# A change to a kernel

A Trainium2 kernel in raw Bass. Each change is traced through the code before it is run; then its result is given, and at the end why.

## The inputs

From the reference program:

~~~python
kernel_name = 'mk_early_fusion_d1_tok_img1024_r4_94a5b7'
~~~

The reference program's inputs, by name, type and shape:

~~~text
x: float32 [64, 3, 96, 96]
txt: float32 [64, 77, 256]
L0_tok_W: float32 [256, 768]
L0_tok_b: float32 [256]
L0_tok_cls_token: float32 [1, 1, 256]
L0_tok_pos_enc: float32 [1, 37, 256]
L0_attn_Wq: float32 [256, 256]
L0_attn_bq: float32 [256]
L0_attn_Wk: float32 [256, 256]
L0_attn_bk: float32 [256]
L0_attn_Wv: float32 [256, 256]
L0_attn_bv: float32 [256]
L0_attn_Wo: float32 [256, 256]
L0_attn_bo: float32 [256]
L0_ffn_gate_w: float32 [8, 256]
L0_ffn_w_gate: float32 [8, 128, 256]
L0_ffn_w_up: float32 [8, 128, 256]
L0_ffn_w_down: float32 [8, 256, 128]
~~~

## The kernel

This version passes the check below. Parts that the changes do not touch are left out, as marked.

~~~python
from contextlib import ExitStack
import numpy as np
import concourse.bass as bass
from concourse import mybir
F32 = mybir.dt.float32
F32R = mybir.dt.float32r
BF16 = mybir.dt.bfloat16
I32 = mybir.dt.int32
U32 = mybir.dt.uint32
ALU = mybir.AluOpType
ACT = mybir.ActivationFunctionType
AX_X = mybir.AxisListType.X
P = 128
IMAGES = 64
PAIRS = IMAGES // 2
PATCHES = 36
CLS_AT = PATCHES
TXT = 77
TOK = PATCHES + 1 + TXT
TOKENS = IMAGES * TOK
D = 256
KC = D // P
FEAT = 768
FC = FEAT // P
# ... lines 25 to 31 stand in the diff
ROW = D + 4
MEAN, GAIN, ID = D, D + 1, D + 2
GROUP = 2
QW = GROUP * 2 * TOK
PT = IMAGES * PATCHES // P
POS_TILES = 9
SEL_W = P + PATCHES + 1
POS_N, POS_LOW = PATCHES + 3, 64
POS_K = POS_LOW + 48
TILES = (TOKENS + EXPERTS * (P - 1)) // P
# ... lines 42 to 49 left out
CONSTS = {
    "c_ident": (P, P), "c_earlier": (TOK, TOK), "c_mask": (P, KVW), "c_weight8": (TOK, EXPERTS),
    "c_region": (P, 2 * EXPERTS), "c_regcol": (EXPERTS, 1), "c_tri": (EXPERTS, ENDS_W), "c_gap": (EXPERTS, ENDS_W),
    "c_before": (EXPERTS, EXPERTS),
}
CONST_W = sum(w for _, w in CONSTS.values())
SLOT_W = EARLY_TILES * EXPERTS + EARLY_TILES
ROW_SETS = [range(0, 1), range(1, 2), range(2, 3), range(3, 4), range(4, 6), *(range(n, min(n + 3, 32)) for n in range(6, 32, 3))]
KGW = D + EXPERTS
RANK_AT, EARLY_AT = KC * KVW, 320
# ... lines 60 to 65 stand in the diff
class Turn:
    def __init__(self, m, c, unroll=4):
        self.m, self.c, self.unroll, self.fixed = m, c, unroll, isinstance(m, int)
        self.n = unroll * m + c
    def __add__(self, k):
        return Turn(self.m, self.c + k, self.unroll)
    def __sub__(self, k):
        return Turn(self.m, self.c - k, self.unroll)
    def had(self, back):
        return not self.fixed or self.n - back >= 0
    def within(self, count):
        return not self.fixed or 0 <= self.n < count
# ... lines 78 to 83 left out
def build(nc, x, txt, w_tok, pos, wq, bq, wkgv, wo, wo_rows, bias, drop, bias_kv, bo_col, wgu_in, wdown_in, ids, consts, slots, out):
    scratch = nc.dram_tensor("sorted_rows", (EXPERTS * REGION + P, ROW), F32, kind="Internal").ap()
    with ExitStack() as ctx:
        def sb(name, shape, dt=F32, at=ctx):
            return at.enter_context(nc.sbuf_tensor(name, shape, dt))
        def parts(name, shape, at=ctx):
# ... lines 90 to 106 left out
        ones_bf = sb("ones_bf", [P, TOK], BF16)
# ... lines 108 to 113 left out
        con, at = {}, 0
# ... lines 115 to 117 left out
        ident, mask = con["c_ident"], con["c_mask"]
# ... lines 119 to 123 left out
        stats1 = sb("stats1", [TOK, 2, 6])
# ... lines 125 to 150 left out
            w_tok_hi, w_tok_lo = parts("w_tok", [P, FC, D], room)
            bias_s = sb("bias_s", [BIAS_R, KGW], at=room)
            drop_s = sb("drop_s", [P, DROP_W], at=room)
            bias_kv_s = sb("bias_kv_s", [1, 2 * D], at=room)
            bo_s = sb("bo_s", [P, KC, BIAS_R], at=room)
            average = sb("average", [P, P], at=room)
        with ExitStack() as room:
            q_exp = sb("q_exp", [P, QW], at=room)
            q_relu = sb("q_relu", [P, QW], at=room)
            qT = sb("qT", [P, 2, KC, QW], at=room)
# ... lines 161 to 168 stand in the diff
            attnT_hi, attnT_lo = parts("attnT", [P, KC, 2 * TOK], room)
            rows = sb("rows", [TOK, 4, 2, ROW], at=room)
            stats2 = sb("stats2", [TOK, 2, 6], at=room)
            mv2 = sb("mv2", [TOK, 4, 2, 2], at=room)
            ve2 = sb("ve2", [TOK, 2], at=room)
            rstd2 = sb("rstd2", [TOK, 4, 2], at=room)
            mean_neg = sb("mean_neg", [TOK, 4, 2], at=room)
            ratio = sb("ratio", [TOK, 2], at=room)
            logits = sb("logits", [TOK, 2, 2, EXPERTS], at=room)
            top = sb("top", [TOK, 2, 2], at=room)
# ... lines 179 to 192 left out
        staging = rows_all[:, TILES // 2:, :].rearrange("p t w -> p (t w)")
        X_UNIT = FC * P
        sizes = [4 * X_UNIT, FC * D, KC * (KGW + D), KC * D, KC * KGW, KC * D]
        starts = [sum(sizes[:n]) for n in range(len(sizes) + 1)]
        assert starts[-1] <= staging.shape[1]
        x_in, w_tok_raw, wkgv_raw, wq_raw, wo_raw, wo_rows_s = (staging[:, a:b] for a, b in zip(starts, starts[1:]))
        wkgv_k, wq_k = wkgv_raw.rearrange("p (k w) -> p k w", k=KC), wq_raw.rearrange("p (k w) -> p k w", k=KC)
        wo_gate = wo_raw.rearrange("p (k w) -> p k w", k=KC)[:, :, D:]
        b_kg = ps("b_kg", [P, 2, 512])
        b_v = ps("b_v", [P, 512])
# ... lines 203 to 208 stand in the diff
        def down_bank(m):
            return (b_w, b_att)[m.slot(2)][:, 1, 0:DUO * D]
        gate_mean, wo_gates, bo_gate = b_v[:, 0:EXPERTS], b_v[:, EXPERTS:3 * EXPERTS], b_v[0:BIAS_R, 3 * EXPERTS:4 * EXPERTS]
        def turn_attn_bank(p):
            return b_t if p < PAIRS - 1 else b_att[:, 0, :]
        def out_banks(p):
            return b_w if p < PAIRS - 1 else b_att
        def rank_bank(p):
            return b_att[0:TOK, int(p == PAIRS - 3), RANK_AT:RANK_AT + 2 * EXPERTS]
        early_held, early_ends = b_att[0:EXPERTS, 0, EARLY_AT:EARLY_AT + 1], b_att[0:1, 0, EARLY_AT:EARLY_AT + ENDS_W]
        early_before = b_att[0:EXPERTS, 0, EARLY_AT + 32:EARLY_AT + 33]
        region_ends, region_end = b_att[0:1, 1, RANK_AT:RANK_AT + EXPERTS], b_att[0:EXPERTS, 1, EARLY_AT:EARLY_AT + 1]
        tile_ends = b_att[0:1, 1, EARLY_AT + 32:EARLY_AT + 32 + ENDS_W]
# ... lines 222 to 236 left out
        s_prep = sem("s_prep")
# ... lines 238 to 254 left out
        stats1_done = sem("stats1_done")
        mv1_ready = sem("mv1_ready")
        rstd1_step = sem("rstd1_step")
# ... lines 258 to 260 left out
        xnT_lo_ready = sem("xnT_lo_ready")
# ... lines 262 to 267 left out
        v_ready = sem("v_ready")
# ... lines 269 to 277 left out
        attnT_lo_ready = sem("attnT_lo_ready")
# ... lines 279 to 329 left out
        def straight(steps, step):
            for i in steps:
                step(Turn(0, i))
# ... lines 333 to 356 left out
        def pos_bank(n):
            return (b_w[:, 0, :], b_w[:, 1, :], b_t[:, :], b_v[:, :], b_kg[:, 1, :])[n]
        def patch_bank(t):
            bank = (b_att, b_kg)[(t.c // 2) % 2]
# ... lines 361 to 363 left out
        def _(sp):
# ... lines 365 to 390 left out
            def cls_rows(n):
                half = slice(n * IMAGES // 2, (n + 1) * IMAGES // 2)
                sp.dma_start(rows_all[CLS_AT:CLS_AT + 1, half, 0:D],
                             cls_row[:].rearrange("p (a d) -> p a d", a=1).to_broadcast([1, IMAGES // 2, D])
# ... lines 395 to 464 left out
            sp.wait_ge(s_prep, 1)
# ... lines 466 to 483 left out
        def _(pool):
            G = nc.gpsimd
            def rstd1_of(p):
                k = p % 8
                pool.wait_ge(s_prep, 1)
                pool.wait_ge(mv1_ready, p + 1)
                if p >= 1:
                    pool.wait_ge(rstd1_step, 5 * p)
                if p >= 8:
                    pool.wait_ge(logits_ready, p - 7)
                G.tensor_scalar(ve1[:, 0, :], mv1[:, p % 2, :, 1], LN_EPS, None, ALU.add).then_inc(rstd1_step, 1)
                G.tensor_scalar(ve1[:, 1, :], mv1[:, p % 2, :, 0], -1.0, None, ALU.mult).then_inc(rstd1_step, 1)
                pool.wait_ge(rstd1_step, 5 * p + 2)
                G.tensor_tensor(rstd1[:, k, :], ve1[:, 0, :], half_neg[0:TOK, :], ALU.pow).then_inc(rstd1_step, 1)
                pool.wait_ge(rstd1_step, 5 * p + 3)
                G.tensor_tensor(shift1[:, k, :], ve1[:, 1, :], rstd1[:, k, :], ALU.mult).then_inc(rstd1_step, 1)
                G.tensor_tensor(spread1[:, k, :], ve1[:, 0, :], rstd1[:, k, :], ALU.mult).then_inc(rstd1_step, 1)
# ... lines 501 to 530 left out
            def scatter(p):
# ... lines 532 to 538 left out
                pool.wait_ge(place_ready, p + 1)
                G.tensor_copy(place[:, k, :], place_f[:, k, :]).then_inc(field_step, 1)
                pool.wait_ge(field_step, 4 * p + 4)
                for b in range(2):
                    G.indirect_dma_start(
                        out=scratch[0:EXPERTS * REGION, :],
                        out_offset=bass.IndirectOffsetOnAxis(ap=place[:, k, b:b + 1], axis=0),
                        in_=rows[:, k, b, :], in_offset=None).then_inc(scattered[k], 16)
            def step(i):
                if 0 <= i - 3:
# ... lines 549 to 556 stand in the diff
            done = [0]
            def bias_link(ins):
                ins.then_inc(bias_step, 1)
                done[0] += 1
                pool.wait_ge(bias_step, done[0])
            def bias_parts(columns):
                for r, first in enumerate(BIAS_ROWS):
                    below = slice(first, BIAS_R)
                    whole, part = bias_s[below, columns], bias_bf[below, columns]
                    bias_link(G.tensor_copy(part, whole))
# ... lines 567 to 569 left out
            def drop_first(weights, columns):
                width = columns.stop - columns.start
                return G.tensor_tensor(weights, weights, drop_s[:, columns].rearrange("p (k w) -> p k w", k=1).to_broadcast([P, KC, width]),
# ... lines 573 to 575 left out
            pool.wait_ge(s_bias, 16 * len(BIAS_ROWS))
            bias_parts(slice(0, D))
            pool.wait_ge(s_weights, 16 * WEIGHT_DMAS)
            drop_first(wkgv_k[:, :, D:KGW], slice(D, KGW)).then_inc(dropped, 1)
            drop_first(wkgv_k[:, :, 0:D], slice(0, D)).then_inc(dropped, 1)
            drop_first(wkgv_k[:, :, KGW:], slice(KGW, KGW + D)).then_inc(dropped, 1)
            pool.wait_ge(dropped, 2)
            G.tensor_scalar(wkgv_k[0:1, 0, 0:D], bias_kv_s[:, 0:D], 1.0, None, ALU.add).then_inc(dropped, 1)
            pool.wait_ge(dropped, 4)
            G.tensor_copy(wkgv_k[0:1, 0, KGW:], bias_kv_s[:, D:]).then_inc(dropped, 1)
# ... lines 586 to 591 stand in the diff
            pool.wait_ge(s_const, 16 * CONST_DMAS)
            pool.wait_ge(s_posb, 1)
            pool.wait_ge(patches_ready, PT)
            for i in range(PAIRS + 1):
                step(i)
            count_chosen(PAIRS - 2)
            scatter(PAIRS - 3)
            count_chosen(PAIRS - 1)
            rstd2_of(PAIRS - 2)
            top_value(PAIRS - 2)
# ... lines 602 to 605 left out
            def duo_step(j):
                if (j - 1).within(DUOS):
                    m = j - 1
                    pool.wait_ge(result_ready, m.upto())
                    for t in tiles_of(m):
                        k = t.slot(RESULT_RING)
                        G.indirect_dma_start(
                            out=out, out_offset=bass.IndirectOffsetOnAxis(ap=rows_all[:, t.n, ID:ID + 1].bitcast(I32), axis=0),
# ... lines 614 to 617 left out
        def _(act):
            S = nc.scalar
            def unit(u):
# ... lines 621 to 624 left out
                S.copy(xp_hi[:, u.slot(X_RING)].rearrange("p f n -> p (f n)"), x_in[:, k * X_UNIT:(k + 1) * X_UNIT]).then_inc(x_hi_ready, 1)
            def turned(bank=b_t):
                return bank[:, 0:4 * TOK].rearrange("p (k t) -> p k t", k=KC)
            def attention_high(p):
# ... lines 629 to 631 left out
                S.copy(attnT_hi[:], turned(turn_attn_bank(p))).then_inc(attnT_hi_ready, 1)
            def tanh(p):
# ... lines 634 to 636 left out
                S.activation(tanh_top[:, p % 2, :], top_n[:, p % 2, :], ACT.Tanh, scale=0.5).then_inc(tanh_ready, 1)
            def centred(p):
                act.wait_ge(rstd2_step, 5 * p + 2)
                for b in range(2):
                    last = S.activation(rows[:, p % 4, b, 0:D], rows[:, p % 4, b, 0:D], ACT.Identity,
                                        bias=mean_neg[:, p % 4, b:b + 1])
                last.then_inc(centred_ready, 1)
            def normalised(p):
                act.wait_ge(rstd1_step, 5 * p + 5)
                if p >= 1:
                    act.wait_ge(turn_done, p)
                for b in range(2):
                    last = S.activation(xn[:, b, 1:], rows_all[0:TOK, 2 * p + b, 1:D], ACT.Identity,
                                        bias=shift1[:, p % 8, b:b + 1], scale=rstd1[:, p % 8, b:b + 1])
                last.then_inc(xn_ready, 1)
            def keys(p):
                act.wait_ge(kg_done, p + 1)
                if p >= 4:
                    act.wait_ge(logits_ready, p - 3)
                S.copy(gate_part[:, p % 4], b_kg[0:TOK, :, D:KGW]).then_inc(gate_part_ready, 1)
                if p >= 1:
                    act.wait_ge(k_ready, p)
                S.activation(k_exp[:], b_kg[0:TOK, :, 0:D], ACT.Exp, bias=one_neg[0:TOK, :]).then_inc(kv_parts, 1)
            def values(p):
# ... lines 661 to 674 stand in the diff
                if p >= 4:
                    act.wait_ge(q_done, p - 2)
                S.copy(of_pair(xnT_hi, p), turned()).then_inc(xnT_hi_ready, 1)
            def queries(h):
                c = h % KC
                act.wait_ge(q_done, h + 1)
                if h >= 1:
                    act.wait_ge(q_ready, h)
                S.activation(q_exp[:], b_w[:, c, 0:QW], ACT.Exp, bias=bq_s[:, c:c + 1])
                S.activation(q_relu[:], b_w[:, c, 0:QW], ACT.Relu, bias=bq_s[:, c:c + 1]).then_inc(q_parts, 1)
            def step(i):
                if 0 <= i - 2:
# ... lines 687 to 706 stand in the diff
                half, at = slice(h * FC // 2, (h + 1) * FC // 2), slice(h * FC // 2 * D, (h + 1) * FC // 2 * D)
                act.wait_ge(arrived, 16)
                S.copy(w_tok_hi[:, half].rearrange("p f d -> p (f d)"), w_tok_raw[:, at]).then_inc(w_hi, 1)
            def positions(n):
                act.wait_ge(pos_done, n + 2)
                S.copy(posb[:, 2 * n:2 * n + 2].rearrange("p t d -> p (t d)"), pos_bank(n)).then_inc(posb_ready, 1)
            def positions_last():
                act.wait_ge(pos_done, 1)
                S.copy(posb[:, POS_TILES - 1], pos_bank(4)[:, 0:D]).then_inc(posb_ready, 1)
                S.copy(cls_row[:], pos_bank(4)[0:1, D:2 * D]).then_inc(posb_ready, 1)
            def weight_high(n):
# ... lines 718 to 723 left out
                S.copy(hi[:].rearrange("p k d -> p (k d)"), raw).then_inc(weight_hi, 1)
# ... lines 725 to 730 left out
            unit(Turn(0, 1))
            positions_last()
            positions(0)
            unit(Turn(0, 2))
            positions(1)
            positions(2)
            unit(Turn(0, 3))
            positions(3)
            for n in range(4, PT):
                unit(Turn(0, n))
# ... lines 741 to 746 stand in the diff
                step(i)
            def duo_step(j):
                if (j - 1).within(DUOS):
                    m = j - 1
                    act.wait_ge(turn_a_done, m.upto())
                    if m.had(3):
                        act.wait_ge(down_done, m.upto(3))
                    S.copy(duo(actT, m, 3), turn_a_bank(m).rearrange("p (t n) -> p t n", t=DUO)).then_inc(actT_ready, 1)
                if j.within(DUOS):
                    m = j
                    act.wait_ge(gu_done, m.upto())
                    for t in tiles_of(m):
                        last = S.activation(silu_g[:, t.slot(4)], b_gu[m.slot(2)][:, t.slot(2) * D:t.slot(2) * D + INNER], ACT.Silu,
                                            scale=rows_all[:, t.n, GAIN:GAIN + 1])
                    last.then_inc(silu_ready, 1)
                if (j + 2).within(DUOS):
                    m = j + 2
                    act.wait_ge(turn_x_done, m.upto())
                    S.copy(duo(xsT, m, 3).rearrange("p t k n -> p (t k n)"), b_x[m.slot(2)]).then_inc(xsT_ready, 1)
            attention_high(PAIRS - 2)
            S.activation(silu_ahead[:], bq_s[:, 0:1], ACT.Silu)
# ... lines 768 to 780 left out
        def _(dve):
# ... lines 782 to 791 left out
            V.memset(ones_bf[:], 1.0).then_inc(s_prep, 1)
# ... lines 793 to 829 left out
                return bank[:, 0:4 * TOK].rearrange("p (k t) -> p k t", k=KC)
            def stats_1(p):
                for k, pairs in enumerate(ROW_SETS):
                    if p == pairs[0]:
                        dve.wait_ge(patch_in[k], 16 * len(row_pieces(pairs)))
                if p == 0:
                    dve.wait_ge(s_cls_rows, 16)
                if p == PAIRS // 2:
                    dve.wait_ge(s_cls_rows, 32)
# ... lines 839 to 845 stand in the diff
                dve.wait_ge(xnT_hi_ready, p + 1)
                low(of_pair(xnT_lo, p), turned(), of_pair(xnT_hi, p)).then_inc(xnT_lo_ready, 1)
            def attention_low(p):
                dve.wait_ge(attnT_hi_ready, p + 1)
                low(attnT_lo[:], turned(turn_attn_bank(p)), attnT_hi[:]).then_inc(attnT_lo_ready, 1)
            def masked(p):
# ... lines 852 to 860 stand in the diff
                dve.wait_ge(q_parts, h + 1)
                if g >= 2:
                    dve.wait_ge(apply_done, GROUP * (g - 1))
                V.scalar_tensor_tensor(qT[:, g % 2, h % KC], q_exp[:], 1.0, q_relu[:], ALU.min, ALU.add).then_inc(q_ready, 1)
            def keys(p):
                dve.wait_ge(kv_parts, p + 1)
                if p >= 1:
                    dve.wait_ge(kvm_done, p)
                V.scalar_tensor_tensor(k_sb[:], k_exp[:], 1.0, b_kg[0:TOK, :, 0:D], ALU.min, ALU.max).then_inc(k_ready, 1)
# ... lines 870 to 882 left out
            def stats_2(p):
                dve.wait_ge(h2_ready, p + 1)
                if p >= 4:
                    dve.wait_ge(rstd2_step, 5 * (p - 3))
                stats(lambda b: rows[:, p % 4, b, 0:D], stats2, mv2[:, p % 4], stats2_done, mv2_ready, p)
            def attention(p):
                dve.wait_ge(den_done, p + 1)
                V.reciprocal(z[:], den[:]).then_inc(z_done, 1)
                dve.wait_ge(z_done, p + 1)
# ... lines 892 to 903 stand in the diff
                dve.wait_ge(logits_ready, p + 1)
                if p >= 2:
                    dve.wait_ge(top_n_ready, p - 1)
                V.tensor_reduce(top[:, p % 2, :], logits[:, p % 2], AX_X, ALU.max).then_inc(top_ready, 1)
                dve.wait_ge(top_ready, p + 1)
                for b in range(2):
                    last = V.scalar_tensor_tensor(ranked[:, b, :], logits[:, p % 2, b, :], top[:, p % 2, b:b + 1],
                                                  con["c_weight8"], ALU.is_equal, ALU.mult)
                last.then_inc(ranked_ready, 1)
# ... lines 913 to 918 left out
                V.tensor_tensor(chosen[:, p % 2], ranked[:],
                                first[:].rearrange("p (b a) -> p b a", a=1).to_broadcast([TOK, 2, EXPERTS]),
# ... lines 921 to 934 left out
            def early_link(ins, count):
                ins.then_inc(early_chain, 1)
                dve.wait_ge(early_chain, count)
# ... lines 938 to 948 left out
            def over_slots(ap):
                return ap.rearrange("p (a e) -> p a e", a=1).to_broadcast([1, EARLY_TILES, EXPERTS])
# ... lines 951 to 963 left out
            def step(i):
                if 0 <= i - 1:
                    masked(i - 1)
                if i == EARLY_PAIRS + 4:
                    early_count()
                if i == EARLY_PAIRS + 5:
                    early_ends_out()
                if 0 <= i - 4:
                    places(i - 4)
                if i == EARLY_PAIRS + 5:
                    early_slots()
                if i == EARLY_PAIRS + 6:
# ... lines 976 to 991 stand in the diff
                if 0 <= i - 1:
# ... lines 993 to 998 stand in the diff
                                ALU.subtract).then_inc(gate_step, 1)
            def gate_columns():
                dve.wait_ge(gate_pe, 2)
                dve.wait_ge(s_bias, 16 * len(BIAS_ROWS))
                V.tensor_copy(wo_gate, wo_gates.rearrange("p (k e) -> p k e", k=KC)).then_inc(gate_step, 1)
                V.tensor_copy(bias_s[:, D:KGW], bo_gate).then_inc(bo_gate_ready, 1)
            def weight_low(n):
                whole, high, to = ((wkgv_raw, wkgv_hi, wkgv_lo), (wq_raw, wq_hi, wq_lo), (wo_raw, wo_hi, wo_lo))[n]
                dve.wait_ge(weight_hi, n + 1)
                low(to[:].rearrange("p k d -> p (k d)"), whole, high[:].rearrange("p k d -> p (k d)")).then_inc(weight_step, 1)
            def room_setup():
# ... lines 1010 to 1022 stand in the diff
                if j.within(DUOS):
                    m = j
                    dve.wait_ge(silu_ready, m.upto())
                    if m.had(2):
                        dve.wait_ge(turn_a_done, m.upto(2))
                    for t in tiles_of(m):
                        up = t.slot(2) * D + INNER
                        last = V.scalar_tensor_tensor(act_u[:, t.slot(4)], b_gu[m.slot(2)][:, up:up + INNER], rows_all[:, t.n, GAIN:GAIN + 1],
                                                      silu_g[:, t.slot(4)], ALU.mult, ALU.mult)
# ... lines 1032 to 1043 left out
            def table_link(ins, count):
                ins.then_inc(table_step, 1)
                dve.wait_ge(table_step, count)
# ... lines 1047 to 1092 left out
        def _(pe):
            T = nc.tensor
            def product(to, left, right, start, stop):
                (left_hi, left_lo), (right_hi, right_lo) = left, right
                T.matmul(to, left_hi, right_hi, start=start, stop=False)
                T.matmul(to, left_hi, right_lo, start=False, stop=False)
                return T.matmul(to, left_lo, right_hi, start=False, stop=stop)
# ... lines 1100 to 1110 left out
            def rank(p):
# ... lines 1112 to 1120 left out
                if p == PAIRS - 2:
                    pe.wait_ge(attnT_lo_ready, PAIRS)
# ... lines 1123 to 1125 left out
                T.matmul(ranks, earlier[:], chosen[:, p % 2].rearrange("p b e -> p (b e)"), start=True, stop=False)
                T.matmul(ranks[:, EXPERTS:], ones_bf[0:TOK, :], chosen[:, p % 2, 0, :], start=False, stop=False)
                for b in range(2):
                    last = T.matmul(ranks, ones_bf[:, :], so_far[:, p % 2, b:b + 1, :].to_broadcast([P, 2, EXPERTS]),
                                    start=False, stop=(b == 1))
                last.then_inc(rank_done, 1)
            def key_value(p):
                pe.wait_ge(k_ready, p + 1)
                pe.wait_ge(v_ready, p + 1)
                if p == 0:
                    pe.wait_ge(room_ready, 1)
                else:
# ... lines 1138 to 1149 stand in the diff
                    for b in range(2):
                        at = (2 * c + b) * TOK
                        last = T.transpose(turn_attn_bank(p)[:, at:at + TOK], attn[:, b, c * P:(c + 1) * P], ident[0:TOK, 0:TOK])
                last.then_inc(turn_attn_done, 1)
            def tokens_of(p, b, k):
                at = slice(b * TOK, (b + 1) * TOK)
                return of_pair(xnT_hi, p)[:, k, at], of_pair(xnT_lo, p)[:, k, at]
            def project_keys(p):
                pe.wait_ge(xnT_lo_ready, p + 1)
                if p >= 1:
# ... lines 1160 to 1166 left out
            def project_values(p):
                if p >= 1:
                    pe.wait_ge(v_ready, p)
                for b in range(2):
                    to = b_v[0:TOK, b * D:(b + 1) * D]
# ... lines 1172 to 1174 left out
            def project_out(p):
                pe.wait_ge(attnT_lo_ready, p + 1)
# ... lines 1177 to 1179 left out
                for b in range(2):
                    to = out_banks(p)[0:TOK, b, 0:KGW]
                    T.matmul(to, ones_bf[:], bias_bf[:], start=True, stop=False)
                    for c in range(KC):
                        at = slice(b * TOK, (b + 1) * TOK)
                        last = product(to, (attnT_hi[:, c, at], attnT_lo[:, c, at]), (wo_hi[:, c, :], wo_lo[:, c, :]),
                                       False, c == KC - 1)
                last.then_inc(wo_done, 1)
            def apply(p):
                pe.wait_ge(kv_ready, p + 1)
                pe.wait_ge(q_ready, KC * (p // GROUP + 1))
                if p >= 3:
                    pe.wait_ge(place_ready, p - 2)
# ... lines 1193 to 1204 stand in the diff
                    for b in range(2):
                        at = (2 * k + b) * TOK
                        last = T.transpose(b_t[:, at:at + TOK], xn[:, b, k * P:(k + 1) * P], ident[0:TOK, 0:TOK])
                last.then_inc(turn_done, 1)
            def queries(h):
                g, c = h // KC, h % KC
                pe.wait_ge(xnT_lo_ready, GROUP * (g + 1))
                if h >= 3:
                    pe.wait_ge(logits_ready, h - 2)
# ... lines 1214 to 1220 left out
            def early_count():
                pe.wait_ge(so_far_ready, EARLY_PAIRS)
                pe.wait_ge(attn_ready, EARLY_PAIRS + 3)
                for b in range(2):
                    last = T.matmul(early_held, so_far[:, EARLY_PAIRS % 2, b, :], ones_bf[:, 0:1], start=(b == 0), stop=(b == 1))
                last.then_inc(early_pe, 1)
            def early_slots():
                pe.wait_ge(early_chain, 3)
                pe.wait_ge(attn_ready, EARLY_PAIRS + 4)
                T.matmul(early_ends, early_f[:, 0:1], con["c_tri"], start=True, stop=True)
                T.matmul(early_before, con["c_before"], early_f[:, 0:1], start=True, stop=True).then_inc(early_pe, 1)
            def step(i):
                if i == EARLY_PAIRS + 4:
                    early_count()
                if i == EARLY_PAIRS + 5:
                    early_slots()
                if 0 <= i - 4:
                    rank(i - 4)
                if 0 <= i - 1:
                    key_value(i - 1)
                if 0 <= i - 2:
                    turn_attention(i - 2)
# ... lines 1243 to 1257 stand in the diff
                pe.wait_ge(s_prep, 1)
                pe.wait_ge(dropped, 1)
                pe.wait_ge(posb_ready, 6)
                for k in range(KC):
                    last = T.matmul(gate_mean, average[:], wkgv_k[:, k, D:KGW], start=(k == 0), stop=(k == KC - 1))
                last.then_inc(gate_pe, 1)
            def gate_weights():
                pe.wait_ge(gate_step, 1)
                for c in range(KC):
                    for k in range(KC):
                        at = k * D + c * P
                        T.matmul(wo_gates[:, c * EXPERTS:(c + 1) * EXPERTS], wo_rows_s[:, at:at + P], gate_c[:, k, :],
                                 start=(k == 0), stop=(k == KC - 1))
                for k in range(KC):
                    last = T.matmul(bo_gate, bo_s[:, k, :], gate_c[:, k, :], start=(k == 0), stop=(k == KC - 1))
                last.then_inc(gate_pe, 1)
            def early_step(n):
                pe.wait_ge(s_const, 16 * CONST_DMAS)
                step(n)
# ... lines 1277 to 1282 stand in the diff
                T.matmul(pos_bank(4)[0:1, D:2 * D], pos_r[:, SEL_W - 1:SEL_W], pos_r[:, SEL_W:],
                         start=True, stop=True).then_inc(pos_done, 1)
# ... lines 1285 to 1293 stand in the diff
            pe.wait_ge(patches_ready, PT)
            for i in range(PAIRS):
                step(i)
            expert_of = [[pe.alloc_register(f"expert{g}_{k}") for k in range(EXPERT_LOAD)] for g in range(2)]
            def load_experts(g):
                if g * EXPERT_LOAD < EARLY_TILES:
                    pe.wait_ge(early_ready, 1)
                else:
                    pe.wait_ge(table_ready, 2)
                pe.reg_load(expert_of[g % 2], slot_expert[0:1, g * EXPERT_LOAD:(g + 1) * EXPERT_LOAD])
            def expert(t):
                return pe.snap(expert_of[t.n // EXPERT_LOAD % 2][t.slot(EXPERT_LOAD)], min_val=0, max_val=EXPERTS - 1)
            def gate_up(m, n):
                t = tiles_of(m)[n]
                e, to = expert(t), b_gu[m.slot(2)][:, n * D:n * D + 2 * INNER]
                for k in range(KC):
                    last = T.matmul(to, xsT[:, t.slot(6), k, :], wgu[:, bass.ds(e, 1), k, :], start=(k == 0), stop=(k == KC - 1))
                return last
            def turn_act(m):
# ... lines 1313 to 1317 left out
                for t in tiles_of(m):
                    last = T.transpose(turn_a_bank(m)[:, t.slot(2) * P:(t.slot(2) + 1) * P], act_u[:, t.slot(4)], ident)
                last.then_inc(turn_a_done, 1)
            def turn_rows(m):
                if m.n == 0:
                    pe.wait_ge(v_ready, PAIRS)
                if m.n == 1:
                    pe.wait_ge(attnT_lo_ready, PAIRS - 1)
                pe.wait_ge(row_loaded[m.n % 4], 16 * DUO * (m.n // 4 + 1))
                for t in tiles_of(m):
                    for k in range(KC):
                        at = (t.slot(2) * KC + k) * P
                        last = T.transpose(b_x[m.slot(2)][:, at:at + P], rows_all[:, t.n, k * P:(k + 1) * P], ident)
                last.then_inc(turn_x_done, 1)
            def down(m):
# ... lines 1333 to 1337 left out
                for t in tiles_of(m):
                    e = expert(t)
                    last = T.matmul(down_bank(m)[:, t.slot(2) * D:(t.slot(2) + 1) * D], actT[:, t.slot(6)],
# ... lines 1341 to 1363 left out
            def late_count():
                pe.wait_ge(so_far_ready, PAIRS)
                for b in range(2):
                    T.matmul(region_ends, ones_bf[:, 0:1], so_far[:, PAIRS % 2, b, :], start=(b == 0), stop=(b == 1))
                for b in range(2):
                    last = T.matmul(region_end, so_far[:, PAIRS % 2, b, :], ones_bf[:, 0:1], start=(b == 0), stop=(b == 1))
                last.then_inc(table_pe, 1)
            def late_slots():
                pe.wait_ge(table_step, 4)
                T.matmul(tile_ends, tiles_f[:, 1:2], con["c_tri"], start=True, stop=False)
                T.matmul(tile_ends, early_f[:, 2:3], con["c_gap"], start=False, stop=True).then_inc(table_pe, 1)
# ... lines 1375 to 1391 left out
            duo_step(Turn(0, 1))
            straight(STEPS_B, duo_step)
def constants():
    f = np.float32
    d, h = np.arange(P), np.arange(HPC)
    own = (d[:, None] // DH == h[None, :]).astype(f)
    e = np.arange(EXPERTS)
    region = np.zeros((P, 2 * EXPERTS), f)
    region[TOK, 0:EXPERTS] = e * REGION
# ... lines 1401 to 1407 stand in the diff
        "c_tri": np.concatenate([np.triu(np.ones((EXPERTS, EXPERTS), f)), np.eye(EXPERTS, dtype=f), np.zeros((EXPERTS, 1), f)], axis=1),
        "c_gap": np.concatenate([np.zeros((EXPERTS, EXPERTS), f), np.eye(EXPERTS, dtype=f) - np.eye(EXPERTS, k=-1, dtype=f),
                                 P * np.eye(EXPERTS, 1, dtype=f)], axis=1),
        "c_before": np.triu(np.ones((EXPERTS, EXPERTS), f), 1),
    }
    packed, at = np.zeros((P, CONST_W), f), 0
    for name, (height, width) in CONSTS.items():
        packed[0:height, at:at + width] = tables[name]
        at += width
    return packed
def slot_constants():
    t = np.arange(EARLY_TILES)
    return np.concatenate([np.repeat(t, EXPERTS), t * P]).astype(np.float32)[None]
def selectors():
    s = np.zeros((POS_N, SEL_W), np.float32)
    c = np.arange(SEL_W - 1)
# ... lines 1424 to 1427 left out
def stacked(a):
    s = np.zeros((POS_K, a.shape[1]), np.float32)
# ... lines 1430 to 1435 left out
def bias_columns(bo):
    s = zeros(P, KC, BIAS_R)
    for row in BIAS_ROWS:
        s[:, :, row] = bo.reshape(KC, P).T
    return s
def zeros(*shape):
    return np.zeros(shape, np.float32)
def token_ids():
    at = np.concatenate([np.arange(1, PATCHES + 1), [0], np.arange(PATCHES + 1, TOK)])
    return (np.arange(IMAGES)[None, :] * TOK + at[:, None]).astype(np.int32)
def kernel(**inputs):
# ... lines 1447 to 1455 left out
    layout = {
        "x": patches.transpose(0, 3, 2, 1).reshape(PT, P, -1),
        "txt": v["txt"].transpose(1, 0, 2),
        "w_tok": chunks(v["tok_W"].T).reshape(P, -1),
        "pos": stacked(_np.concatenate([selectors(), _np.concatenate([
            v["tok_pos_enc"][0, 1:], v["tok_b"][None], v["tok_cls_token"].reshape(1, D), v["tok_pos_enc"][0, 0:1]])], axis=1)),
        "wq": chunks(v["attn_Wq"].T).reshape(P, -1),
        "bq": v["attn_bq"].reshape(KC, P).T,
        "wkgv": chunks(_np.concatenate([v["attn_Wk"].T, v["ffn_gate_w"].T, v["attn_Wv"].T], axis=1)).reshape(P, -1),
        "wo": chunks(_np.concatenate([v["attn_Wo"].T, zeros(D, EXPERTS)], axis=1)).reshape(P, -1),
        "wo_rows": chunks(v["attn_Wo"]).reshape(P, -1),
        "bias": biases(v["attn_bo"]),
        "drop": _np.tile(_np.concatenate([v["attn_Wk"][:, 0], v["ffn_gate_w"][:, 0], v["attn_Wv"][:, 0], v["attn_Wq"][:, 0]])[None], (P, 1)),
        "bias_kv": _np.concatenate([v["attn_bk"], v["attn_bv"]])[None],
        "bo_col": bias_columns(v["attn_bo"]),
        "wgu_in": _np.concatenate([v["ffn_w_gate"], v["ffn_w_up"]], axis=1).transpose(2, 0, 1)
# ... lines 1472 to 1487 left out
~~~

## The check

Each version is built for the chip and then run in the instruction-level simulator with its race detector on. The run must end, and the outputs must be finite and agree with the reference within bounds. A version can fail by a data race, a semaphore race, a deadlock, NaN or inf, wrong values, a read of memory that it has not written, or a refusal by the build. The simulator fills memory that was never written with NaN and refuses most reads of bytes that still belong to an earlier tile. The race detector takes semaphore waits and drains, with what follows from them, as order. Queue order serves between TensorE's matmuls and transposes, except in the row-tile case below; on another engine it does not order a compute instruction's write after an earlier compute instruction's read, whatever the distance. It also counts as data races, when nothing orders them, two engines on one PSUM bank and 32-partition quadrant, reads included; two matmuls from different row tiles of one tiling mode into one bank and quadrant; and two Pool instructions in which different Q7 cores both read or both write the same 16 partitions, the cores being counted from each operand's start partition. A wait on an engine's compute instruction covers its earlier compute instructions. Most reads of SBUF or PSUM bytes last written under another tensor's name are refused, padding included.

## Change 1, to the kernel above

~~~diff
--- before.py
+++ after.py
@@ -25,7 +25,9 @@
 HEADS = 16
 DH = D // HEADS
 HPC = P // DH
-KVW = P + HPC
+HALF = P // 2
+KVH = HALF + HPC // 2
+KVW = 2 * KVH
 EXPERTS = 8
 INNER = 128
 REGION = TOKENS + P
@@ -60,6 +62,7 @@
 DUO = 2
 RESULT_RING = 8
 DUOS = TILES // DUO
+WARM_FIRST, WARM_THEN = 26, 28
 BIAS_ROWS, BIAS_R = (0, 64, 96), 112
 DROP_W = KGW + D + D
 X_RING = 3
@@ -161,8 +164,8 @@
             k_exp = sb("k_exp", [TOK, 2, D], at=room)
             k_sb = sb("k_sb", [TOK, 2, D], at=room)
             gate_part = sb("gate_part", [TOK, 4, 2, EXPERTS], at=room)
-            v_sb = sb("v_sb", [TOK, 2, KC, KVW], at=room)
-            kv_sb = sb("kv_sb", [P, 2, KC, KVW], at=room)
+            v_sb = sb("v_sb", [TOK, 2, KC, 2, KVH], at=room)
+            kv_sb = sb("kv_sb", [P, 2 * KC, 2, KVH], at=room)
             den = sb("den", [TOK, 2, HEADS], at=room)
             z = sb("z", [TOK, 2, HEADS], at=room)
             attn = sb("attn", [TOK, 2, D], at=room)
@@ -203,6 +206,7 @@
         b_att = ps("b_att", [P, 2, 512])
         b_w = ps("b_w", [P, 2, 512])
         b_t = ps("b_t", [P, 512])
+        b_kv = b_att[:, 0, 0:2 * KC * KVH].rearrange("p (a w) -> p a w", w=KVH)
         b_x, b_gu = (b_v[:, :], b_t[:, :]), (b_kg[:, 0, :], b_kg[:, 1, :])
         def turn_a_bank(m):
             return (b_w, b_att)[m.slot(2)][:, 0, 0:DUO * P]
@@ -549,8 +553,8 @@
                     rstd2_of(i - 3)
                 if 0 <= i - 4:
                     scatter(i - 4)
-                if 0 <= i + 3 < PAIRS:
-                    rstd1_of(i + 3)
+                if 0 <= i + 4 < PAIRS:
+                    rstd1_of(i + 4)
                 if 0 <= i - 3:
                     top_value(i - 3)
                     count_chosen(i - 3)
@@ -586,6 +590,7 @@
             drop_first(wq_k, slice(KGW + D, DROP_W)).then_inc(dropped, 1)
             pool.wait_ge(bo_gate_ready, 1)
             bias_parts(slice(D, KGW))
+            step(-4)
             step(-3)
             step(-2)
             step(-1)
@@ -661,14 +666,14 @@
                 act.wait_ge(kvp_done, p + 1)
                 if p >= 1:
                     act.wait_ge(kvm_done, p)
-                S.copy(v_sb[:, :, :, 0:P].rearrange("p b k e -> p (b k) e"),
-                       b_v[0:TOK, :].rearrange("p (a e) -> p a e", e=P)).then_inc(v_ready, 1)
+                S.copy(v_sb[:, :, :, :, 0:HALF].rearrange("p b k j e -> p (b k j) e"),
+                       b_v[0:TOK, :].rearrange("p (a e) -> p a e", e=HALF)).then_inc(v_ready, 1)
             def denominators(p):
                 act.wait_ge(apply_done, p + 1)
                 if p >= 1:
                     act.wait_ge(z_done, p)
-                heads = b_att[0:TOK, :, 0:KC * KVW].rearrange("p b (k w) -> p b k w", k=KC)
-                S.activation(den[:].rearrange("p b (k h) -> p b k h", k=KC), heads[:, :, :, P:KVW], ACT.Identity,
+                halves = b_att[0:TOK, :, 0:KC * KVW].rearrange("p b (a w) -> p b a w", w=KVH)
+                S.activation(den[:].rearrange("p b (a h) -> p b a h", h=HPC // 2), halves[:, :, :, HALF:KVH], ACT.Identity,
                              bias=z_eps[0:TOK, :]).then_inc(den_done, 1)
             def tokens_high(p):
                 act.wait_ge(turn_done, p + 1)
@@ -687,20 +692,22 @@
                     attention_high(i - 2)
                 if 0 <= i - 4:
                     tanh(i - 4)
-                if 0 <= i + 2 < PAIRS:
-                    normalised(i + 2)
+                if i != 0 and 0 <= i + 3 < PAIRS:
+                    normalised(i + 3)
                 if 0 <= i:
                     keys(i)
                 if i == 0:
+                    tokens_high(2)
                     queries(0)
+                    normalised(3)
                 if 0 <= i:
                     values(i)
-                if 0 <= i + 2 < PAIRS:
-                    tokens_high(i + 2)
                 if 0 <= i - 3:
                     centred(i - 3)
                 if 0 <= i - 1:
                     denominators(i - 1)
+                if i != -1 and 0 <= i + 3 < PAIRS:
+                    tokens_high(i + 3)
                 if 0 <= i < PAIRS - 1:
                     queries(i + 1)
             def w_tok_part(h, arrived):
@@ -741,6 +748,7 @@
                 if 12 <= n < 15:
                     weight_high(n - 12)
             act.wait_ge(s_small, 16 * SMALL_DMAS)
+            step(-3)
             step(-2)
             step(-1)
             for i in range(PAIRS):
@@ -839,7 +847,7 @@
                 dve.wait_ge(s_in[p % 2], 16 * (p // 2 + 1))
                 if p >= 2:
                     dve.wait_ge(rstd1_step, 5 * (p - 1))
-                if 1 <= p <= 3:
+                if 1 <= p <= 4:
                     dve.wait_ge(mv1_ready, p)
                 stats(lambda b: rows_all[0:TOK, 2 * p + b, 0:D], stats1, mv1[:, p % 2], stats1_done, mv1_ready, p)
             def tokens_low(p):
@@ -852,9 +860,8 @@
                 dve.wait_ge(kvm_done, p + 1)
                 if p >= 1:
                     dve.wait_ge(apply_done, p)
-                V.tensor_tensor(kv_sb[:].rearrange("p b k w -> p (b k) w"),
-                                b_att[:, :, 0:KC * KVW].rearrange("p b (k w) -> p b k w", k=KC),
-                                mask.rearrange("p (a w) -> p a w", a=1).to_broadcast([P, 2 * KC, KVW]),
+                V.tensor_tensor(kv_sb[:], b_kv.rearrange("p a (j w) -> p a j w", j=1).to_broadcast([P, 2 * KC, 2, KVH]),
+                                mask.rearrange("p (a j w) -> p a j w", a=1, j=2).to_broadcast([P, 2 * KC, 2, KVH]),
                                 ALU.mult).then_inc(kv_ready, 1)
             def queries(h):
                 g = h // KC
@@ -892,12 +899,12 @@
                 dve.wait_ge(apply_done, p + 1)
                 if p >= 1:
                     dve.wait_ge(turn_attn_done, p)
-                heads = b_att[0:TOK, :, 0:KC * KVW].rearrange("p b (k w) -> p b k w", k=KC)
+                halves = b_att[0:TOK, :, 0:KC * KVW].rearrange("p b (a w) -> p b a w", w=KVH)
                 for b in range(2):
                     last = V.tensor_tensor(
-                        attn[:, b, :].rearrange("p (k h e) -> p k h e", k=KC, h=HPC),
-                        heads[:, b, :, 0:P].rearrange("p k (h e) -> p k h e", h=HPC),
-                        z[:, b, :].rearrange("p (k h a) -> p k h a", k=KC, a=1).to_broadcast([TOK, KC, HPC, DH]),
+                        attn[:, b, :].rearrange("p (a h e) -> p a h e", a=2 * KC, h=HPC // 2),
+                        halves[:, b, :, 0:HALF].rearrange("p a (h e) -> p a h e", h=HPC // 2),
+                        z[:, b, :].rearrange("p (a h o) -> p a h o", a=2 * KC, o=1).to_broadcast([TOK, 2 * KC, HPC // 2, DH]),
                         ALU.mult)
                 last.then_inc(attn_ready, 1)
             def route(p):
@@ -976,16 +983,17 @@
                     early_rows()
                 if 0 <= i - 2:
                     attention_low(i - 2)
+                if i == 0:
+                    keys(0)
+                    tokens_low(2)
                 if 0 <= i:
                     queries(i)
-                if 0 <= i + 3 < PAIRS:
-                    stats_1(i + 3)
+                if 0 <= i + 4 < PAIRS:
+                    stats_1(i + 4)
                 if 0 <= i - 3:
                     route(i - 3)
-                if 0 <= i:
+                if 0 < i:
                     keys(i)
-                if 0 <= i + 2 < PAIRS:
-                    tokens_low(i + 2)
                 if 0 <= i - 2:
                     residual(i - 2)
                     gate_logits(i - 2)
@@ -993,6 +1001,8 @@
                     attention(i - 1)
                 if 0 <= i - 2:
                     stats_2(i - 2)
+                if 0 <= i + 3 < PAIRS:
+                    tokens_low(i + 3)
             def gate_centred():
                 dve.wait_ge(gate_pe, 1)
                 V.tensor_tensor(gate_c[:], wkgv_k[:, :, D:KGW], gate_mean.rearrange("p (k e) -> p k e", k=1).to_broadcast([P, KC, EXPERTS]),
@@ -1010,13 +1020,13 @@
                 for n in (PT - 2, PT - 1):
                     patches_out(Turn(0, n))
                 dve.wait_ge(patches_ready, PT)
-                V.memset(v_sb[:, :, :, P:], 1.0)
+                V.memset(v_sb[:, :, :, :, HALF:], 1.0)
                 V.memset(rows[:, :, :, ID + 1:], 0.0).then_inc(room_ready, 1)
             units(dve, unit, [
                 position, lambda: w_tok_part(0), 0, lambda: w_tok_part(1), 1, 2, 3, 4, 5, tables, *range(6, 10),
                 gate_centred, 10, 11, gate_columns, 12, lambda: weight_low(0), 13, lambda: weight_low(1), lambda: stats_1(0), 14,
                 lambda: weight_low(2), lambda: stats_1(1), 15, 16, 17, lambda: tokens_low(0), lambda: stats_1(2),
-                lambda: tokens_low(1), room_setup])
+                lambda: tokens_low(1), room_setup, lambda: stats_1(3)])
             for i in range(PAIRS):
                 step(i)
             def duo_step(j):
@@ -1138,12 +1148,14 @@
                     pe.wait_ge(attn_ready, p)
                 for b in range(2):
                     for c in range(KC):
-                        last = T.matmul(b_att[:, b, c * KVW:(c + 1) * KVW], k_sb[:, b, c * P:(c + 1) * P],
-                                        v_sb[:, b, c, :], start=True, stop=True)
+                        for j in range(2):
+                            at = c * P + j * HALF
+                            last = T.matmul(b_kv[j * HALF:(j + 1) * HALF, b * KC + c], k_sb[:, b, at:at + HALF],
+                                            v_sb[:, b, c, j, :], start=True, stop=True)
                 last.then_inc(kvm_done, 1)
             def turn_attention(p):
                 pe.wait_ge(attn_ready, p + 1)
-                pe.wait_ge(xnT_lo_ready, min(p + 4, PAIRS))
+                pe.wait_ge(xnT_lo_ready, min(p + 5, PAIRS))
                 if p == PAIRS - 1:
                     pe.wait_ge(attnT_lo_ready, p)
                 for c in range(KC):
@@ -1193,12 +1205,12 @@
                 for b in range(2):
                     for c in range(KC):
                         last = T.matmul(b_att[0:TOK, b, c * KVW:(c + 1) * KVW], of_pair(qT, p)[:, c, b * TOK:(b + 1) * TOK],
-                                        kv_sb[:, b, c, :], start=True, stop=True)
+                                        kv_sb[:, b * KC + c].rearrange("p j w -> p (j w)"), start=True, stop=True)
                 last.then_inc(apply_done, 1)
             def turn_tokens(p):
                 pe.wait_ge(xn_ready, p + 1)
-                if p >= 4:
-                    pe.wait_ge(attnT_lo_ready, p - 3)
+                if p >= 5:
+                    pe.wait_ge(attnT_lo_ready, p - 4)
                 elif p >= 1:
                     pe.wait_ge(xnT_lo_ready, p)
                 for k in range(KC):
@@ -1243,15 +1255,16 @@
                 if 0 <= i:
                     project_keys(i)
                 if i == 0:
+                    turn_tokens(2)
                     queries(0)
                 if 0 <= i:
                     project_values(i)
-                if 0 <= i + 2 < PAIRS:
-                    turn_tokens(i + 2)
                 if 0 <= i - 2:
                     project_out(i - 2)
                 if 0 <= i - 1:
                     apply(i - 1)
+                if i != -1 and 0 <= i + 3 < PAIRS:
+                    turn_tokens(i + 3)
                 if 0 <= i < PAIRS - 1:
                     queries(i + 1)
             def gate_centre():
@@ -1277,6 +1290,9 @@
             def position(t, bank, at):
                 start = t * P % PATCHES
                 return T.matmul(bank[:, at:at + D], pos_r[:, start:start + P], pos_r[:, SEL_W:], start=True, stop=True)
+            def warm(count):
+                for _ in range(count):
+                    T.matmul(b_att[0:TOK, 0, 0:TOK], ones_bf[:], ones_bf[:], start=True, stop=True)
             def positions():
                 pe.wait_ge(pos_split, 2)
                 position(POS_TILES - 1, pos_bank(4), 0)
@@ -1285,9 +1301,12 @@
                 for n in range(4):
                     position(2 * n, pos_bank(n), 0)
                     position(2 * n + 1, pos_bank(n), D).then_inc(pos_done, 1)
+            pe.wait_ge(s_prep, 1)
+            warm(WARM_FIRST)
             positions()
+            warm(WARM_THEN)
             units(pe, unit, [0, 1, 2, lambda: pe.wait_ge(posb_ready, 2), *range(3, 9), gate_centre, 9, 10, gate_weights,
-                             *range(11, 16), lambda: early_step(-2), 16, lambda: early_step(-1), 17])
+                             *range(11, 16), lambda: early_step(-3), 16, lambda: early_step(-2), 17])
             pe.wait_ge(s_posb, 1)
             pe.wait_ge(weight_step, 3)
             pe.wait_ge(bias_step, 12)
@@ -1401,7 +1420,7 @@
     tables = {
         "c_ident": np.eye(P, dtype=f),
         "c_earlier": np.triu(np.ones((TOK, TOK), f), 1),
-        "c_mask": np.concatenate([np.repeat(own, DH, axis=1), own], axis=1),
+        "c_mask": np.concatenate([np.concatenate([np.repeat(part, DH, axis=1), part], axis=1) for part in np.split(own, 2, axis=1)], axis=1),
         "c_weight8": np.tile((EXPERTS - e).astype(f), (TOK, 1)),
         "c_region": region,
         "c_regcol": (e * REGION).astype(f)[:, None],
~~~

### Trace

1. The hunks, in order.
 - Constants: `HALF` = 64, `HPC` = 128/16 = 8, `KVH` = 68, `KVW` = 136 as before. `WARM_FIRST, WARM_THEN` are new.
 - `v_sb`, `kv_sb`: reshaped, same bytes. `b_kv`: view of `b_att` bank 0, columns 0:272.
 - Pool: `rstd1_of(i + 4)`, extra `step(-4)`.
 - ACT: `values` and `denominators` views; `normalised`/`tokens_high` moved to `i + 3`, with a special order at i = 0; extra `step(-3)`.
 - DVE: the `stats_1` bound becomes `1 <= p <= 4`; `masked` and `attention` views; step 0 runs `keys(0)`, `tokens_low(2)` early; `stats_1(i + 4)`; `tokens_low(i + 3)` last; `stats_1(3)` after `room_setup`.
 - PE: half-width key-value matmuls; waits `p + 5` and `p - 4`; `turn_tokens` moved; warm matmuls into `b_att` bank 0; early steps -3, -2.
 - `c_mask`: split into two halves.

2. Key-value values. For j, `k_sb[:, b, at:at + HALF]` gives M = 64 and `v_sb[:, b, c, j, :]` gives 68 columns, written to partitions 64j..64j+63, slot `b * KC + c`. The mask row for partition p has ones only in half j = p // 64, so `kv_sb[:, a, j, :]` is K-half j times V-half j on its own partitions and zero on the others. `apply` reads 136 columns, laid out 64 + 4 + 64 + 4. `halves` picks `HALF:KVH` for denominators, 2×4×4 = 32 per row as in `den`. `attention` pairs (a 4, h 4, e 16) = 256. All shapes agree.

3. Does the column split collide in PSUM? The two j outputs start at partitions 0 and 64, with K = 114 rows in one row tile, so only the column tiles differ. The Trainium skill's PSUM page lets different column tiles share a bank. `start=True` clears only the written quadrants, and each product is one complete matmul. `rank_bank` begins at 272 in bank 0, past the 272 columns of `b_kv`. All four slots are fully written, and `v_sb[:, :, :, :, HALF:]` gets its ones in `room_setup` before `room_ready`. Closed.

4. `b_att` reuse. `key_value(p)` waits `attn_ready, p`; `masked` waits `kvm_done, p + 1`; `apply` waits `kv_ready, p + 1`, so both banks are rewritten only after `masked` has read bank 0. Closed.

5. Warm matmuls. `ones_bf` is memset with `then_inc(s_prep, 1)` and PE waits `s_prep, 1`. They write `b_att`, before the units that reuse that bank on the same queue; nothing reads them. Closed.

6. Start-up order for a deadlock.
 - Pool steps -4..-1 give rstd1 of pairs 0..3; pair 3 needs `mv1_ready` 4 from `stats_1(3)`, which needs `rstd1_step` 10, from pair 1.
 - PE turns pairs 0 and 1 in early steps -3 and -2, pair 2 in step 0 after `project_keys(0)`, then pair 3.
 - ACT normalises 0, 1, 2 before step 0 and pair 3 inside it, after `turn_done` 3.
 - DVE in step 0: `keys(0)`, `tokens_low(2)`, `queries(0)`, `stats_1(4)`, `tokens_low(3)`. Each waits on an earlier item of another queue. No cycle.

7. `b_t` and the xnT ring. Step 5, `turn_attention(3)` waits `xnT_lo_ready` 8 (pair 7, turned in step 4). `turn_tokens(8)` waits `attnT_lo_ready` 4 (pair 3). `tokens_high(8)` waits `q_done` 6, which is `queries(5)`, issued after pair 4's projections; if the ring holds four pairs, that covers it. The last turn, pair 31, comes in step 28. Closed on the printed lines.

8. Is `stats1` safe now? It is one buffer, `[TOK, 2, 6]`, with no ring. Each `stats_1(p)` writes it, and the aggregation to `mv1[:, p % 2]`, marked by `mv1_ready`, reads it. A next write must wait for that earlier read, since queue order does not order a DVE write after an earlier DVE read. The explicit line is `if 1 <= p <= 4: dve.wait_ge(mv1_ready, p)`. Pairs from 5 on need another chain.

9. That chain in a middle trip, i = 10: `stats_1(14)`, then `keys(10)` raising `k_ready` to 11. In step 11, `masked(10)` waits `kvm_done` 11; PE raised that after `pe.wait_ge(k_ready, p + 1)` = 11, so it covers `keys(10)` and the earlier `stats_1(14)`. `stats_1(15)` is then safe. In the old code step 0 also had `stats_1(3)` before `keys(0)`, so pair 4 was covered in the same way.

10. The same chain for pair 5, in step 1. `keys(0)` now stands before `stats_1(4)`, and the later call is under `if 0 < i:`. `masked(0)` waits `kvm_done` 1, which reaches only `k_ready` 1, before `stats_1(4)`. Does another wait cover it?
 - `tokens_low(3)` waits `xnT_hi_ready` 4: ACT waited `turn_done` 4, PE `xn_ready` 4 and `xnT_lo_ready` 3. That is `tokens_low(2)`, before `stats_1(4)`. `normalised(3)` waits `rstd1_step` 20, hence only `mv1_ready` 4.
 - `queries(1)` waits `q_parts` 2: ACT waited `q_ready` 1, from `queries(0)`, again before `stats_1(4)`; PE `queries(1)` waits `xnT_lo_ready` 2.
 - `stats_1(5)` itself waits `rstd1_step` 5·4 = 20, pair 3's statistics. `mv1_ready` 5 is waited for by `rstd1_of(4)`, whose increments are 21 to 25.
 - `v_ready` 1 comes from `values(0)`, whose printed waits do not reach it either.
 None returns `mv1_ready` 5 or `xnT_lo_ready` 4 to DVE before the write.

11. Could an unprinted line close it? The body of `stats` and the SP loads behind `s_in` are left out. A wait on `mv1_ready` inside `stats` would make the explicit line in `stats_1` redundant. A wait on `stats1_done` for pair 4 covers that pair's statistics writes, not the aggregation that reads them afterwards. `s_in[1]` at 48 is a load count; its SP wait is not printed.

12. Does `stats2` have the same fault? `stats_2(p)` waits `h2_ready, p + 1`, apparently raised by the residual later on the DVE queue than the previous `stats_2`, so that buffer would be covered. `mv1` is guarded by `rstd1_step`. The gap concerns `stats1` only, and only pair 5: in step 2 `masked(1)` reaches `keys(1)`, after `stats_1(5)`.

13. Weighing. The half-width products, mask, banks and start-up order hold. The one fault found is the write of `stats1` for pair 5 against pair 4's aggregation read: moving `keys(0)` ahead of `stats_1(4)` removed the covering chain while the explicit wait stops at 4. It is independent of data and met in step 1. The forecast is a data race on `stats1`, with the unprinted waits as the remaining doubt.

Verdict before the run: it fails with a data race (chance of passing: 27 in 100).

### Result

The version failed with a data race.

~~~text
RaceCondition: Single-core race (core 0)
WRITE(stats1) without proper synchronization with prior op READ(stats1) which is DVE instruction #83, but this WRITE is only synchronized with DVE instructions through #82.
Prior Instruction I-4122 : DVE BNStatsAggregate wait:S[stats1_done]>=5 out=[dt.float32@mv1_set:[[8, 114], [1, 2]]] in=[dt.float32@stats1_set:[[12, 114], [1, 6]]] 
Current Instruction I-4132 : DVE BNStats wait:S[rstd1_step]>=20 out=[dt.float32@stats1_set:[[12, 114], [1, 6]]] in=[dt.float32@rows_all_set+2600:[[16640, 114], [1, 256]]] 
~~~

## Trying a fix

Step 10 found this fault. I-4122, waiting `stats1_done` >= 5, aggregates pair 4. I-4132 starts `stats_1(5)`: its offset 2600 is 10·260 (`ROW`), hence pair 5, and 20 is 5·4. The explicit `mv1_ready` wait stops at pair 4 and has to include pair 5.

~~~diff
--- before.py
+++ after.py
@@ -848,5 +848,5 @@
                 if p >= 2:
                     dve.wait_ge(rstd1_step, 5 * (p - 1))
-                if 1 <= p <= 4:
+                if 1 <= p <= 5:
                     dve.wait_ge(mv1_ready, p)
                 stats(lambda b: rows_all[0:TOK, 2 * p + b, 0:D], stats1, mv1[:, p % 2], stats1_done, mv1_ready, p)
~~~

`stats_1(5)` now waits for `mv1_ready` 5, raised by pair 4's aggregation earlier on DVE, so it closes the reported read-to-write gap and cannot form a cycle. For pair 6, `masked(1)` follows `keys(1)`, which stands after `stats_1(5)`; later pairs follow the same pattern. The remaining risk is a second fault hidden by this one, in left-out waits or the moved start-up calls. That risk is modest. Chance of passing: 87 in 100.

The patched version passed the check.

The run confirms that waiting for `mv1_ready` 5 before pair 5's statistics clears the reported race; the patched version was not run on a chip. The added wait is a real order on pair 4's aggregates and cures the fault. It gives up only the freedom to begin `stats_1(5)` before those aggregates finish, and keeps every line of the change's reordering. The try's forecast left room for a second fault behind this one; the check found none.

## Why change 1 failed

The rule that decides the case comes from the check's statement: on DVE, queue order does not order a write after an earlier read. Before the change, `stats_1(3)` stood ahead of `keys(0)`, so `masked(0)` covered it before `stats_1(4)`, and the explicit guard to 3 was enough.

The Trainium skill's PSUM page describes the DVE queue as strict FIFO, and the Trainium skill's page "VectorE: DVE Perf Modes" warns about a read after a write. Neither version was run on a chip, so whether this write after a read, with other DVE work between, does harm there is open.

The trace in hindsight. The forecast was right, and step 10 decided it. Step 11's doubt about the left-out body of `stats` is settled: no wait there covered the read. Step 7's ring of four pairs and step 12's `h2_ready` source rested on left-out lines. The patched version leaves both as they were, and its pass supports, in the simulator, the start-up order of step 6.

To carry over. When a software pipeline gains a stage or its first trip is reordered, recheck for each reused buffer which semaphore chain covers its last read before the next write, trip by trip, until the steady chain takes over from the explicit start-up wait.
